# A change to a kernel

A Trainium2 kernel in raw Bass. Each change is traced through the code before it is run; then its result is given, and at the end why.

## The inputs

The reference program's inputs, by name, type and shape:

~~~text
L0_attn_hidden_states: float32 [2, 512, 512]
L0_attn_Wq: float32 [512, 4096]
L0_attn_bq: float32 [4096]
L0_attn_Wk: float32 [512, 4096]
L0_attn_bk: float32 [4096]
L0_attn_Wv: float32 [512, 4096]
L0_attn_bv: float32 [4096]
L0_attn_Wo: float32 [4096, 512]
L0_attn_bo: float32 [512]
L0_attn_gq: float32 [4096]
L0_attn_gk: float32 [4096]
L0_ffn_W_base: float32 [512, 512]
L0_ffn_b_base: float32 [512]
L0_ffn_W_gate: float32 [8, 512]
L0_ffn_W_thr: float32 [1, 512]
L0_ffn_b_thr: float32 [1]
L0_ffn_A: float32 [8, 16, 512]
L0_ffn_B: float32 [8, 512, 16]
~~~

## The kernel

This version passes the check below. Parts that the changes do not touch are left out, as marked.

~~~python
from contextlib import ExitStack
import concourse.bass as bass
from concourse import mybir
F32 = mybir.dt.float32
F32R = mybir.dt.float32r
F16 = mybir.dt.float16
ALU = mybir.AluOpType
ACT = mybir.ActivationFunctionType
AX = mybir.AxisListType
P = 128
def build(nc, x, w_qk, w_v, w_o, tables, bo, w_base, w_in, b_t, b_base, b_thr, out):
    NT = x.shape[0]
    D = x.shape[2]
    C = D // P
    HEADS = w_qk.shape[0]
    INNER = HEADS * P
    PAIRS = HEADS // 2
    TB = NT // 2
    S = TB * P
    TOK = NT * P
    E = 8
    R = P // E
    IN = P + E + 1
    WIDE = 2 * P
    LN_EPS, RMS_EPS = 1e-5, 1e-6
    SCORE_SCALE = float(P) ** -0.5
    assert C == TB == 4 and S == 512
    BY_BATCH = [(par, g) for b in range(2) for par in range(2) for g in (2 * b, 2 * b + 1)]
    q_k_scratch = nc.dram_tensor("q_k_scratch", [HEADS, P, 2, TOK], F32, kind="Internal").ap()
    with ExitStack() as ctx:
        def sb(name, shape, dt=F32, stack=ctx):
            return stack.enter_context(nc.sbuf_tensor(name, shape, dt))
        def sem(name):
            return ctx.enter_context(nc.semaphore(name))
        ps = ctx.enter_context(nc.psum_tensor("ps", [P, 8, 512], F32))
        SCORE, YB, VB, OB = 0, 4, 6, 7
        P_UP, V_DOWN = 2.0 ** 14, 2.0 ** -14
        X = (0, 1, 2, 3, 2, 3, 6, 7)
        Z = ((4, 5, 6, 7), (7, 2, 3, 6))
        HIDDEN = (2, 0)
        BASE = ((0, 1, 4, 5), (4, 5, 6, 7))
        HW = (6, 2)
        y = sb("y", [P, NT, D])
        xh = sb("xh", [P, C, TOK], F32R)
        xl = sb("xl", [P, C, TOK], F32R)
        ident = sb("ident", [P, P])
        ones = sb("ones", [P, P])
        tab = sb("tab", [P, 5, HEADS])
        wv_stage = sb("wv_stage", [P, C, 2 * P])
        wv_hi = sb("wv_hi", [P, 2, C, 2 * P], F32R)
        wv_lo = sb("wv_lo", [P, 2, C, 2 * P], F32R)
        wo_stage = sb("wo_stage", [P, 2, D])
        bt_hi = sb("bt_hi", [P, D], F32R)
        bt_lo = sb("bt_lo", [P, D], F32R)
        thr_bias = sb("thr_bias", [P, 1])
        stats = sb("stats", [P, 4, NT, 6])
        mv = sb("mv", [P, 4, NT, 2])
        var_eps = sb("var_eps", [P, 4, NT])
        rstd = sb("rstd", [P, 4, NT])
        nmr = sb("nmr", [P, 4, NT])
        sq_eps = sb("sq_eps", [P, 2 * NT])
        q_k_bias = sb("q_k_bias", [P, 2, 2])
        v_bias = sb("v_bias", [P, 2, 1])
        minus_half = sb("minus_half", [P, 2 * NT])
        rms = sb("rms", [P, 2 * NT])
        neg_max = sb("neg_max", [P, 2, TB])
        row_sum = sb("row_sum", [P, 2, TB])
        row_rec = sb("row_rec", [P, 2, TB])
        row_inv = sb("row_inv", [P, 2, TB])
        sb("step_to_128", [P, 24])
        with ExitStack() as a_only:
            wa_stage = sb("wa_stage", [P, 2, 2, C, P], F32, a_only)
            wa_hi = sb("wa_hi", [P, 2, 2, C, P], F32R, a_only)
            wa_lo = sb("wa_lo", [P, 2, 2, C, P], F32R, a_only)
            qk_out = sb("qk_out", [P, 2, 2, TOK], F32, a_only)
            squares = sb("squares", [P, 2, 2, TOK], F32, a_only)
            acc = sb("acc", [P, 2, TOK], F32, a_only)
        vh = sb("vh", [P, NT, 2 * P], F32R)
        vl = sb("vl", [P, NT, 2 * P], F32R)
        oth = sb("oth", [P, 2, TOK], F32R)
        otl = sb("otl", [P, 2, TOK], F32R)
        pth = sb("pth", [P, TB, S], F32R)
        ptl = sb("ptl", [P, TB, S], F32R)
        wo_hi = sb("wo_hi", [P, 2, 2, D], F32R)
        wo_lo = sb("wo_lo", [P, 2, 2, D], F32R)
        qk_in = sb("qk_in", [P, 4, 2, S])
        qk_hi = sb("qk_hi", [P, 2, 2, S], F32R)
        qk_lo = sb("qk_lo", [P, 2, 2, S], F32R)
        rms_row = sb("rms_row", [P, 2, TOK])
        z = sb("z", [P, TB, S])
        pair_q = sb("pair_q", [P, 2, TB, S], F16)
        pair_k = sb("pair_k", [P, 2, TB, TB, P], F16)
        def factors(b, w):
            return rms_row[:, w, b * S:(b + 1) * S]
        wb_hi = wv_hi[:, :, :, :].rearrange("p a c n -> p (a c n)").rearrange("p (c n) -> p c n", c=C)
        wb_lo = wv_lo[:, :, :, :].rearrange("p a c n -> p (a c n)").rearrange("p (c n) -> p c n", c=C)
        in_hi = wo_hi[:, 0].rearrange("p h n -> p (h n)")[:, 0:w_in.shape[1]]
        in_lo = wo_lo[:, 0].rearrange("p h n -> p (h n)")[:, 0:w_in.shape[1]]
        wb_stage = rms_row[:, :, :].rearrange("p w n -> p (w n)").rearrange("p (c n) -> p c n", c=C)
        in_stage = wo_stage[:, :, :].rearrange("p h n -> p (h n)")[:, 0:w_in.shape[1]]
        bt_stage = wv_stage[:, 2:4, :].rearrange("p a n -> p (a n)")
        last_pth = qk_hi[:, :, :, :].rearrange("p a w n -> p (a w) n")
        last_ptl = qk_lo[:, :, :, :].rearrange("p a w n -> p (a w) n")
        x_again = qk_in[:, :, :, :].rearrange("p a w n -> p (a w) n")
        hw = rms_row[:, 0, :].rearrange("p (b n) -> p b n", b=2)
        hw_hi, hw_lo = pth, ptl
        bb = wv_stage[:, 0:2, :].rearrange("p a n -> p (a n)")
        g_e = sb("g_e", [P, NT, E])
        g_p = ones[:, 0:NT * E].rearrange("p (t e) -> p t e", e=E)
        g_w = ones[:, NT * E:2 * NT * E].rearrange("p (t e) -> p t e", e=E)
        g_s = tab[:, 0:3, :].rearrange("p a h -> p (a h)")[:, 0:10 * NT].rearrange("p (k t) -> p k t", t=NT)
        x_loaded = [sem(f"x_loaded{t}") for t in range(NT)]
        tab_loaded = sem("tab_loaded")
        const_ready = sem("const_ready")
        stats_ready = sem("stats_ready")
        mv_ready = sem("mv_ready")
        chain = sem("chain")
        nmr_ready = sem("nmr_ready")
        var_ready = sem("var_ready")
        rstd_ready = sem("rstd_ready")
        x_normed = [sem("x_normed0"), sem("x_normed1")]
        x_turned = sem("x_turned")
        xh_ready = sem("xh_ready")
        xl_ready = sem("xl_ready")
        wa_loaded = [sem("wa_loaded0"), sem("wa_loaded1")]
        wa_hi_ready = sem("wa_hi_ready")
        wa_lo_ready = sem("wa_lo_ready")
        qk_product = sem("qk_product")
        bias_ready = sem("bias_ready")
        sq_ready = sem("sq_ready")
        qk_out_ready = sem("qk_out_ready")
        acc_ready = sem("acc_ready")
        stored = [sem("stored0"), sem("stored1")]
        col_sums = sem("col_sums")
        rms_ready = sem("rms_ready")
        diag_ready = sem("diag_ready")
        rms_spread = sem("rms_spread")
        rms_row_ready = sem("rms_row_ready")
        y_set = sem("y_set")
        wv_loaded = sem("wv_loaded")
        wo_loaded = sem("wo_loaded")
        wv_hi_ready = sem("wv_hi_ready")
        wv_lo_ready = sem("wv_lo_ready")
        wo_hi_ready = sem("wo_hi_ready")
        wo_lo_ready = sem("wo_lo_ready")
        qk_loaded = [sem(f"qk_loaded{s}") for s in range(4)]
        qk_scaled = sem("qk_scaled")
        qk_hi_ready = sem("qk_hi_ready")
        qk_lo_ready = sem("qk_lo_ready")
        scores_ready = sem("scores_ready")
        max_ready = sem("max_ready")
        exp_ready = sem("exp_ready")
        rec_ready = sem("rec_ready")
        inv_ready = sem("inv_ready")
        high_ready = sem("high_ready")
        low_ready = sem("low_ready")
        turn_begun = sem("turn_begun")
        high_turned = sem("high_turned")
        low_turned = sem("low_turned")
        pth_begun = sem("pth_begun")
        pth_ready = sem("pth_ready")
        ptl_ready = sem("ptl_ready")
        v_product = sem("v_product")
        vh_ready = sem("vh_ready")
        vl_ready = sem("vl_ready")
        y_product = sem("y_product")
        o_product = sem("o_product")
        oth_ready = sem("oth_ready")
        otl_ready = sem("otl_ready")
        y_added = sem("y_added")
        ffn_loaded = sem("ffn_loaded")
        ffn_hi_ready = sem("ffn_hi_ready")
        ffn_lo_ready = sem("ffn_lo_ready")
        bb_loaded = sem("bb_loaded")
        x_reloaded = sem("x_reloaded")
        y_normed = sem("y_normed")
        x_added = sem("x_added")
        z_ready = [sem("z_ready0"), sem("z_ready1")]
        z_turned = sem("z_turned")
        zh_ready = sem("zh_ready")
        zl_ready = sem("zl_ready")
        hidden_ready = sem("hidden_ready")
        gate_in = sem("gate_in")
        gate_exp = sem("gate_exp")
        hw_ready = sem("hw_ready")
        hw_turned = sem("hw_turned")
        hw_hi_ready = sem("hw_hi_ready")
        hw_lo_ready = sem("hw_lo_ready")
        ffn_product = sem("ffn_product")
        ffn_read = sem("ffn_read")
        ffn_normed = sem("ffn_normed")
        out_ready = [sem("out_ready0"), sem("out_ready1")]
        out_stored = sem("out_stored")
        def f32(ap):
            return ap.bitcast(F32)
        block = ctx.enter_context(nc.Block())
        @block.sync
        def _(sp):
            def load_wa(h, par):
                return sp.dma_start(wa_stage[:, par], w_qk[bass.ds(h, 1)].rearrange(
                    "a p w c n -> p (a w) c n")).then_inc(wa_loaded[par], 16)
            for t in range(TB):
                sp.dma_start(y[:, t, :], x[t]).then_inc(x_loaded[t], 16)
            load_wa(0, 0)
            load_wa(1, 1)
            sp.dma_start(tab[:, :, :], tables).then_inc(tab_loaded, 16)
            for t in range(TB, NT):
                sp.dma_start(y[:, t, :], x[t]).then_inc(x_loaded[t], 16)
            sp.dma_start(wv_stage[:, :, :], w_v[0]).then_inc(wv_loaded, 16)
            sp.dma_start(wo_stage[:, :, :], w_o[0]).then_inc(wo_loaded, 16)
            sp.wait_ge(x_turned, NT)
            for t in range(NT):
                sp.dma_start(y[:, t, :], bo).then_inc(y_set, 16)
            def phase_a(i, by_batch=False, last=False):
                for par in range(2):
                    if not last:
                        sp.wait_ge(wa_lo_ready, 2 * i + par + 1)
                        load_wa(2 * i + 2 + par, par)
                    sp.wait_ge(qk_out_ready, 8 * i + (6 + 2 * par if by_batch else 4 * par + 4))
                    sp.dma_start(q_k_scratch[bass.ds(2 * i + par, 1)].rearrange("a p w n -> p (a w) n"),
                                 qk_out[:, par]).then_inc(stored[par], 16)
            phase_a(0, by_batch=True)
            with sp.Fori(1, PAIRS - 1) as i:
                phase_a(i)
            def load_qk(pair, s):
                src = q_k_scratch[bass.ds(2 * pair + s % 2, 1), :, :, (s // 2) * S:(s // 2 + 1) * S]
                sp.dma_start(qk_in[:, s], src.rearrange("a p w n -> p (a w) n")).then_inc(qk_loaded[s], 16)
            sp.wait_ge(stored[0], 16 * (PAIRS - 1))
            sp.wait_ge(stored[1], 16 * (PAIRS - 1))
            for s in range(4):
                load_qk(0, s)
            sp.wait_ge(wv_lo_ready, 2)
            sp.dma_start(wv_stage[:, :, :], w_v[1]).then_inc(wv_loaded, 16)
            phase_a(PAIRS - 1, by_batch=True, last=True)
            sp.wait_ge(stored[0], 16 * PAIRS)
            sp.wait_ge(stored[1], 16 * PAIRS)
            def step(p, s, first=False, weights=True, more=True):
                n = 4 * p + s
                if more:
                    sp.wait_ge(qk_lo_ready, n + 1)
                    load_qk(p + 1, s)
                    if s == 1:
                        sp.wait_ge(wo_lo_ready, 2 * p + 2)
                        sp.dma_start(wo_stage[:, :, :], w_o[bass.ds(p + 1, 1)].rearrange(
                            "a p h n -> p (a h) n")).then_inc(wo_loaded, 16)
                    if s == 3 and weights:
                        sp.wait_ge(wv_lo_ready, 2 * p + 4)
                        sp.dma_start(wv_stage[:, :, :], w_v[bass.ds(p + 2, 1)].rearrange(
                            "a p c n -> p (a c) n")).then_inc(wv_loaded, 16)
                sp.wait_ge(high_ready, 4 * n + 4)
                if not (first and s == 0):
                    sp.wait_ge(pth_ready, n)
                sp.sem_inc(turn_begun, 1)
                sp.dma_start_transpose(pair_k[:, 0].rearrange("p i k q -> p (i k) q"),
                                       pair_q[:, 0].rearrange("p i k -> p (i k)")).then_inc(high_turned, 16)
                sp.wait_ge(low_ready, 4 * n + 4)
                if not (first and s == 0):
                    sp.wait_ge(ptl_ready, n)
                sp.sem_inc(turn_begun, 1)
                sp.dma_start_transpose(pair_k[:, 1].rearrange("p i k q -> p (i k) q"),
                                       pair_q[:, 1].rearrange("p i k -> p (i k)")).then_inc(low_turned, 16)
            for s in range(4):
                step(0, s, first=True)
            with sp.Fori(1, PAIRS - 2) as p:
                for s in range(4):
                    step(p, s)
            for s in range(4):
                step(PAIRS - 2, s, weights=False)
            step(PAIRS - 1, 0, more=False)
            step(PAIRS - 1, 1, more=False)
            sp.wait_ge(qk_scaled, 4 * PAIRS)
            sp.dma_start(wb_stage, w_base).then_inc(ffn_loaded, 16)
            sp.wait_ge(wo_lo_ready, 2 * PAIRS)
            sp.dma_start(in_stage, w_in).then_inc(ffn_loaded, 16)
            sp.wait_ge(wv_lo_ready, 2 * PAIRS)
            sp.dma_start(bt_stage, b_t).then_inc(ffn_loaded, 16)
# ... lines 277 to 288 left out
        def _(pool):
# ... lines 290 to 296 left out
            def inverse_root(dst, src, done):
                roots[0] += 1
                pool.wait_ge(var_ready, roots[0])
                pool.tensor_tensor(dst, src, minus_half[:, 0:src.shape[1]], ALU.pow).then_inc(done, 1)
            def ln_roots(stage, t, k):
                inverse_root(rstd[:, stage, t:t + k], var_eps[:, stage, t:t + k], rstd_ready)
# ... lines 303 to 306 left out
            def phase_a(i, first=False):
                for par in range(2):
                    h = 2 * i + par
                    pool.wait_ge(acc_ready, 2 * h + 4)
                    for w in range(2):
                        pool.wait_ge(sq_ready, 5 + 2 * par + w if first else 4 * h + 3 + w)
                        pool.tensor_tensor(acc[:, w, :], acc[:, w, :], squares[:, par, w, :],
                                           ALU.add).then_inc(acc_ready, 1)
            def split_weights(hi_ready, lo_ready, count, lo, stage, hi):
                pool.wait_ge(hi_ready, count)
                pool.tensor_tensor(lo, stage, f32(hi), ALU.subtract).then_inc(lo_ready, 1)
            def split_wv(pair, slot, c):
                split_weights(wv_hi_ready, wv_lo_ready, 2 * pair + c // 2 + 1,
                              wv_lo[:, slot, c:c + 2, :], wv_stage[:, c:c + 2, :], wv_hi[:, slot, c:c + 2, :])
            def split_wo(pair, slot, h):
                split_weights(wo_hi_ready, wo_lo_ready, 2 * pair + h + 1,
                              wo_lo[:, slot, h, :], wo_stage[:, h, :], wo_hi[:, slot, h, :])
# ... lines 324 to 328 left out
            def add_squares(pos):
                par, g = BY_BATCH[pos]
                w, cols = g % 2, slice(g // 2 * S, (g // 2 + 1) * S)
                pool.wait_ge(acc_ready, 2 * HEADS if pos < 2 else 2 * HEADS + pos - 1)
                pool.wait_ge(sq_ready, 8 * (PAIRS - 1) + pos + 1)
                pool.tensor_tensor(acc[:, w, cols], acc[:, w, cols], squares[:, par, w, cols],
                                   ALU.add).then_inc(acc_ready, 1)
            def rms_roots(b):
                cols = slice(NT * b, NT * b + NT)
                inverse_root(rms[:, cols], sq_eps[:, cols], rms_ready)
            def scale_qk(p, s):
                b = s // 2
                pool.wait_ge(qk_loaded[s], 16 * p + 16)
                pool.tensor_tensor(qk_in[:, s], qk_in[:, s], rms_row[:, :, b * S:(b + 1) * S],
                                   ALU.mult).then_inc(qk_scaled, 1)
            def low_qk(s, m):
                pool.wait_ge(qk_hi_ready, m + 1)
                pool.tensor_tensor(qk_lo[:, s % 2], qk_in[:, s], f32(qk_hi[:, s % 2]),
                                   ALU.subtract).then_inc(qk_lo_ready, 1)
            def prepare_qk(p, s, m):
                scale_qk(p, s)
                low_qk(s, m)
# ... lines 351 to 364 left out
            def high_pt(n, dst):
                pool.wait_ge(high_turned, 16 * n + 16)
                if dst is None:
                    pool.wait_ge(o_product, n)
                pool.sem_inc(pth_begun, 1)
                pool.tensor_copy((pth if dst is None else dst)[:, :, :].rearrange("p k (i q) -> p k i q", i=TB),
                                 pair_k[:, 0].rearrange("p i k q -> p k i q")).then_inc(pth_ready, 1)
            def step(p, s, par, turned=True, prepare=True, weights=True):
# ... lines 373 to 393 left out
            pool.wait_ge(high_turned, 16)
            pool.tensor_copy(pth[:, :, :].rearrange("p k (i q) -> p k i q", i=TB),
                             pair_k[:, 0].rearrange("p i k q -> p k i q")).then_inc(pth_ready, 1)
            low_qk(3, 3)
# ... lines 398 to 411 left out
            high_pt(4 * PAIRS - 2, None)
            high_pt(4 * PAIRS - 1, last_pth)
            pool.wait_ge(ffn_hi_ready, 3)
            pool.tensor_tensor(wb_lo, wb_stage, f32(wb_hi), ALU.subtract).then_inc(ffn_lo_ready, 1)
            pool.tensor_tensor(in_lo, in_stage, f32(in_hi), ALU.subtract).then_inc(ffn_lo_ready, 1)
            pool.tensor_tensor(bt_lo[:, :], bt_stage, f32(bt_hi[:, :]), ALU.subtract).then_inc(ffn_lo_ready, 1)
            def add_x(b):
                for t in range(TB * b + 1, TB * b + TB, 2):
                    pool.wait_ge(y_normed, t - b)
                    pool.tensor_tensor(y[:, t, :], y[:, t, :], x_again[:, t, :], ALU.add).then_inc(x_added, 1)
            def add_ffn(t):
                pool.wait_ge(ffn_normed, t + 1)
                pool.tensor_tensor(y[:, t, :], y[:, t, :], x_again[:, t, :], ALU.add).then_inc(out_ready[0], 1)
# ... lines 425 to 440 left out
        def _(act):
            def split_wa(par, count):
                act.wait_ge(wa_loaded[par], count)
                act.activation(wa_hi[:, par], wa_stage[:, par], ACT.Copy).then_inc(wa_hi_ready, 1)
            def norm_x(*tiles):
                for t in tiles:
                    act.wait_ge(nmr_ready, t // 2 + 1)
                    act.activation(y[:, t, :], y[:, t, :], ACT.Identity, bias=nmr[:, 0, t:t + 1],
                                   scale=rstd[:, 0, t:t + 1]).then_inc(x_normed[0], 1)
            def high_x(b):
                for t in range(TB * b, TB * b + TB):
                    act.wait_ge(x_turned, t + 1)
                    act.activation(xh[:, :, t * P:(t + 1) * P],
                                   ps[:, X[t], :].rearrange("p (c n) -> p c n", c=C), ACT.Copy).then_inc(xh_ready, 1)
# ... lines 455 to 461 left out
            def bias_columns(h, par):
                act.activation(q_k_bias[:, par, :], tab[:, 0:2, bass.ds(h, 1)].rearrange(
                    "p w a -> p (w a)"), ACT.Copy).then_inc(bias_ready, 1)
            def square(par, g, count):
                w, b = g % 2, g // 2
                act.wait_ge(qk_product, count)
                act.activation(squares[:, par, w, b * S:(b + 1) * S], ps[:, 4 * par + g, :],
                               ACT.Square, bias=q_k_bias[:, par, w:w + 1]).then_inc(sq_ready, 1)
# ... lines 470 to 478 left out
            def phase_a(i):
                for par in range(2):
                    split_wa(1 - par, 16 * (i + 1 + par))
                    bias_columns(2 * i + par, par)
                    act.wait_ge(bias_ready, 2 * i + par + 1)
                    act.wait_ge(acc_ready, 4 * i + 2 * par + 2)
                    for g in range(4):
                        square(par, g, 8 * i + 4 * par + g + 1)
            def split_wv(pair, slot, c):
                act.activation(wv_hi[:, slot, c:c + 2, :], wv_stage[:, c:c + 2, :],
                               ACT.Copy).then_inc(wv_hi_ready, 1)
            def split_wo(pair, slot, h):
                act.activation(wo_hi[:, slot, h, :], wo_stage[:, h, :], ACT.Copy).then_inc(wo_hi_ready, 1)
# ... lines 492 to 497 left out
            for pos, (par, g) in enumerate(BY_BATCH[0:7]):
# ... lines 499 to 502 left out
                square(par, g, 8 * (PAIRS - 1) + pos + 1)
            def evacuate_v(item, tile, bank):
                act.wait_ge(v_product, item)
                act.activation(vh[:, tile:tile + 2, :], ps[:, bank, :].rearrange("p (t n) -> p t n", t=2),
                               ACT.Copy, scale=V_DOWN).then_inc(vh_ready, 1)
            def prepare_qk(s, m):
                act.wait_ge(qk_scaled, m + 1)
                act.activation(qk_hi[:, s % 2], qk_in[:, s], ACT.Copy).then_inc(qk_hi_ready, 1)
            def spread(b, banks):
                for w in range(2):
                    act.wait_ge(rms_spread, 2 * b + w + 1)
                    act.activation(factors(b, w), ps[:, banks[w], :],
                                   ACT.Copy).then_inc(rms_row_ready, 1)
# ... lines 516 to 526 left out
            def evacuate_o(s, n, bank=OB):
                act.wait_ge(o_product, n + 1)
                sl, b = s % 2, s // 2
                act.activation(oth[:, sl, b * S:(b + 1) * S], ps[:, bank, :], ACT.Identity,
                               bias=v_bias[:, sl, :]).then_inc(oth_ready, 1)
            def exponentials(n, sl, i):
                act.wait_ge(max_ready, 4 * n + i + 1)
                act.activation(ps[:, SCORE + i, :], ps[:, SCORE + i, :], ACT.Exp, bias=neg_max[:, sl, i:i + 1],
                               accum_out=row_sum[:, sl, i:i + 1]).then_inc(exp_ready, 1)
            def high_halves(n, sl, i, first=False):
                if i == 0:
                    act.wait_ge(inv_ready, n + 1)
                    if not first:
                        act.wait_ge(high_turned, 16 * n)
                act.activation(pair_q[:, 0, i, :], ps[:, SCORE + i, :], ACT.Identity,
                               scale=row_inv[:, sl, i:i + 1]).then_inc(high_ready, 1)
            def v_bias_column(h, sl, n):
                act.activation(v_bias[:, sl, :], tab[:, 4, bass.ds(h, 1)], ACT.Copy).then_inc(bias_ready, 1)
                act.wait_ge(bias_ready, HEADS + n + 1)
# ... lines 546 to 562 left out
            def wo_part(pair, slot, h, used):
                def one():
                    act.wait_ge(wo_loaded, 16 * pair + 16)
                    if used is not None:
                        act.wait_ge(y_product, used)
                    split_wo(pair, slot, h)
                return one
            def wv_part(pair, slot, c):
                def one():
                    act.wait_ge(wv_loaded, 16 * pair + 16)
                    split_wv(pair, slot, c)
                return one
            def nothing():
                pass
            def first_wo():
                act.wait_ge(wo_loaded, 16)
                split_wo(0, 0, 0)
                split_wo(0, 0, 1)
            def pair_of_heads(p, par):
                step(p, 0, wo_part(p, par, 1, 8 * p - 8))
                step(p, 1, wv_part(p + 1, 1 - par, 0))
                step(p, 2, wv_part(p + 1, 1 - par, 2))
                step(p, 3, wo_part(p + 1, 1 - par, 0, 8 * p))
# ... lines 586 to 600 left out
            def ffn_weights():
                act.wait_ge(ffn_loaded, 16 * 4)
                act.activation(wb_hi, wb_stage, ACT.Copy).then_inc(ffn_hi_ready, 1)
                act.activation(bt_hi[:, :], bt_stage, ACT.Copy).then_inc(ffn_hi_ready, 1)
                act.wait_ge(y_product, 8 * PAIRS - 8)
                act.activation(in_hi, in_stage, ACT.Copy).then_inc(ffn_hi_ready, 1)
            def norm_y(b):
                act.wait_ge(nmr_ready, 5 + 2 * b)
                for t in range(TB * b + 1, TB * b + TB):
                    act.activation(y[:, t, :], y[:, t, :], ACT.Identity, bias=nmr[:, 1, t:t + 1],
                                   scale=rstd[:, 1, t:t + 1]).then_inc(y_normed, 1)
            def make_z(b):
                act.wait_ge(nmr_ready, 6 + 2 * b)
                for k in range(0, TB, 2):
                    t = TB * b + k
                    if b:
                        act.wait_ge(z_turned, k + 1)
                    act.activation(z[:, k, :], y[:, t, :], ACT.Identity, bias=nmr[:, 2, t:t + 1],
                                   scale=rstd[:, 2, t:t + 1]).then_inc(z_ready[0], 1)
            def high_z(b, tiles):
                for t in (TB * b + k for k in tiles):
                    act.wait_ge(z_turned, t + 1)
                    act.activation(xh[:, :, t * P:(t + 1) * P],
                                   ps[:, Z[b][t % TB], :].rearrange("p (c n) -> p c n", c=C),
                                   ACT.Copy).then_inc(zh_ready, 1)
            def gate_exps(b):
                gb = slice(TB * b, TB * b + TB)
                act.wait_ge(gate_in, 2 * b + 1)
                act.activation(g_e[:, gb, :], g_e[:, gb, :], ACT.Exp).then_inc(gate_exp, 1)
                act.wait_ge(gate_in, 2 * b + 2)
                act.activation(g_s[:, 1, gb], g_s[:, 0, gb], ACT.Exp, scale=-1.0).then_inc(gate_exp, 1)
            def high_hw(b):
                act.wait_ge(hw_turned, b + 1)
                act.activation(hw_hi[:, b, :], ps[:, HW[b], :], ACT.Copy).then_inc(hw_hi_ready, 1)
            def norm_ffn(t, count):
                act.wait_ge(nmr_ready, count)
                act.activation(x_again[:, t, :], x_again[:, t, :], ACT.Identity, bias=nmr[:, 3, t:t + 1],
                               scale=rstd[:, 3, t:t + 1]).then_inc(ffn_normed, 1)
            LAST = 4 * PAIRS - 1
# ... lines 640 to 658 left out
        def _(pe):
            def three(outp, lhs, rhs, first, last):
                pe.matmul(outp, lhs[0], rhs[0], start=first, stop=False)
                pe.matmul(outp, lhs[0], rhs[1], start=False, stop=False)
                return pe.matmul(outp, lhs[1], rhs[0], start=False, stop=last)
            pe.wait_ge(const_ready, 4)
            def turn_x(b):
                for t in range(TB * b, TB * b + TB):
                    pe.wait_ge(x_normed[t % 2], t // 2 + 1)
                    for c in range(C):
                        ins = pe.transpose(ps[:, X[t], c * P:(c + 1) * P], y[:, t, c * P:(c + 1) * P], ident[:, :])
                    ins.then_inc(x_turned, 1)
            def q_or_k(par, g):
                w, b = g % 2, g // 2
                cols = slice(b * S, (b + 1) * S)
                for c in range(C):
                    ins = three(ps[:, 4 * par + g, :], (wa_hi[:, par, w, c], wa_lo[:, par, w, c]),
                                (xh[:, c, cols], xl[:, c, cols]), c == 0, c == C - 1)
                ins.then_inc(qk_product, 1)
# ... lines 678 to 687 left out
            def phase_a(i):
                for par in range(2):
                    pe.wait_ge(wa_lo_ready, 2 * i + par + 1)
                    for g in range(4):
                        q_or_k(par, g)
            with pe.Fori(1, PAIRS - 1) as i:
                phase_a(i)
            def v_item(slot, tile, bank):
                for k in range(2):
                    cols = slice((tile + k) * P, (tile + k + 1) * P)
                    for c in range(C):
                        ins = three(ps[:, bank, 2 * P * k:2 * P * (k + 1)], (xh[:, c, cols], xl[:, c, cols]),
                                    (wv_hi[:, slot, c], wv_lo[:, slot, c]), c == 0, c == C - 1)
                ins.then_inc(v_product, 1)
            def column_sums(b, bank):
                for w in range(2):
                    for t in range(TB):
                        col = NT * b + TB * w + t
                        tok = slice((TB * b + t) * P, (TB * b + t + 1) * P)
                        ins = pe.matmul(ps[:, bank, col:col + 1], acc[:, w, tok], ones[:, 0:1],
                                        start=True, stop=True)
                ins.then_inc(col_sums, 1)
            def spread(b, banks):
                for w in range(2):
                    pe.wait_ge(diag_ready, 2 * b + w + 1)
                    pe.matmul(ps[:, banks[w], :], ones[:, :], factors(b, w),
                              start=True, stop=True).then_inc(rms_spread, 1)
# ... lines 715 to 733 left out
            pe.wait_ge(vl_ready, 1)
            def y_item(slot, tile, bank):
                cols = slice(tile * P, (tile + 1) * P)
                for h in range(2):
                    ins = three(ps[:, bank, :], (oth[:, h, cols], otl[:, h, cols]),
                                (wo_hi[:, slot, h, :], wo_lo[:, slot, h, :]), h == 0, h == 1)
                ins.then_inc(y_product, 1)
            def scores(n, sl, first=False):
                for i in range(TB):
                    if not first:
                        pe.wait_ge(low_ready, 4 * n - 3 + i)
                    rows = slice(i * P, (i + 1) * P)
                    three(ps[:, SCORE + i, :], (qk_hi[:, sl, 0, rows], qk_lo[:, sl, 0, rows]),
                          (qk_hi[:, sl, 1, :], qk_lo[:, sl, 1, :]), True, True).then_inc(scores_ready, 1)
            def attend(n, sl, b, bank=OB, turned=None):
                pe.wait_ge(pth_ready, n + 1)
                pe.wait_ge(ptl_ready, n + 1)
                high, low = turned or (pth, ptl)
                d = slice(sl * P, (sl + 1) * P)
                for k in range(TB):
                    ins = three(ps[:, bank, :], (vh[:, TB * b + k, d], vl[:, TB * b + k, d]),
                                (high[:, k, :], low[:, k, :]), k == 0, k == TB - 1)
                ins.then_inc(o_product, 1)
# ... lines 757 to 764 left out
            def values(p, s, par, n):
                pair, slot = (p + 1, 1 - par) if s == 3 else (p, par)
                pe.wait_ge(wv_lo_ready, 2 * pair + 2)
                pe.wait_ge(vl_ready, n + 1)
                v_item(slot, 2 * ((s + 1) % 4), VB)
            def step(p, s, par):
                n = 4 * p + s
                pe.wait_ge(qk_lo_ready, n + 1)
                scores(n, s % 2)
                values(p, s, par, n)
                rows(p, s, par, n)
                attend(n - 1, (s - 1) % 2, (s - 1) % 4 // 2)
# ... lines 777 to 805 left out
            N = 4 * PAIRS - 2
# ... lines 807 to 824 left out
            pe.wait_ge(y_added, 2 * N - 3)
            attend(N + 1, 1, 1, bank=VB, turned=(last_pth, last_ptl))
            pe.wait_ge(otl_ready, N + 2)
            pe.wait_ge(y_added, 2 * N)
            for t in range(TB):
                y_item(1, TB + t, SCORE + t)
            def turn_z(b, tiles):
                for k in tiles:
                    pe.wait_ge(z_ready[k % 2], 2 * b + k // 2 + 1)
                    for c in range(C):
                        ins = pe.transpose(ps[:, Z[b][k], c * P:(c + 1) * P],
                                           z[:, k, c * P:(c + 1) * P], ident[:, :])
                    ins.then_inc(z_turned, 1)
            def hidden(b):
                for k in range(TB):
                    t = TB * b + k
                    pe.wait_ge(zl_ready, t + 1)
                    cols = slice(t * P, (t + 1) * P)
                    half = slice(WIDE * (k % 2), WIDE * (k % 2 + 1))
                    for c in range(C):
                        rhs = slice(c * IN, c * IN + WIDE)
                        ins = three(ps[:, HIDDEN[b] + k // 2, half], (xh[:, c, cols], xl[:, c, cols]),
                                    (in_hi[:, rhs], in_lo[:, rhs]), c == 0, c == C - 1)
                ins.then_inc(hidden_ready, 1)
            def base(b, k, parts=range(C)):
                cols = slice((TB * b + k) * P, (TB * b + k + 1) * P)
                for c in parts:
                    three(ps[:, BASE[b][k], :], (xh[:, c, cols], xl[:, c, cols]),
                          (wb_hi[:, c, :], wb_lo[:, c, :]), c == 0, False)
            def turn_hw(b):
                pe.wait_ge(hw_ready, b + 1)
                for k in range(TB):
                    ins = pe.transpose(ps[:, HW[b], k * P:(k + 1) * P], hw[:, b, k * P:(k + 1) * P], ident[:, :])
                ins.then_inc(hw_turned, 1)
            def experts(b, k):
                pe.wait_ge(hw_lo_ready, b + 1)
                cols = slice(k * P, (k + 1) * P)
                three(ps[:, BASE[b][k], :], (hw_hi[:, b, cols], hw_lo[:, b, cols]), (bt_hi[:, :], bt_lo[:, :]),
                      False, True).then_inc(ffn_product, 1)
            turn_z(0, range(TB))
            pe.wait_ge(ffn_lo_ready, 3)
            pe.wait_ge(y_added, 2 * N + TB)
            hidden(0)
            for k in range(TB):
                base(0, k)
            turn_hw(0)
            turn_z(1, (0, 1, 2))
            for k in range(TB):
                experts(0, k)
            turn_z(1, (3,))
            pe.wait_ge(ffn_read, 2)
            hidden(1)
            pe.wait_ge(ffn_read, TB)
            for k in range(3):
                base(1, k)
            turn_hw(1)
            base(1, 3, range(C // 2))
            for k in range(3):
                experts(1, k)
            base(1, 3, range(C // 2, C))
            experts(1, 3)
        @block.vector
        def _(dve):
            links, measured, roots = [0], [0], [0]
            def link(ins):
                links[0] += 1
                ins.then_inc(chain, 1)
                dve.wait_ge(chain, links[0])
            def tile_stats(src, stage, t):
                dve.bn_stats(stats[:, stage, t, :], src[:, t, :]).then_inc(stats_ready, 1)
            def tile_moments(stage, t):
                measured[0] += 1
                dve.wait_ge(stats_ready, measured[0])
                dve.bn_aggr(mv[:, stage, t, :], stats[:, stage, t, :]).then_inc(mv_ready, 1)
            def moments(src, stage, tiles, before=None):
                for j, t in enumerate(tiles):
                    if before:
                        before(t)
                    tile_stats(src, stage, t)
                    if j:
                        tile_moments(stage, tiles[j - 1])
                tile_moments(stage, tiles[-1])
            def variances(stage, t, k):
                tiles = slice(t, t + k)
                dve.wait_ge(mv_ready, measured[0])
                dve.tensor_scalar(var_eps[:, stage, tiles], mv[:, stage, tiles, 1], LN_EPS, None,
                                  ALU.add).then_inc(var_ready, 1)
            def wait_roots():
                roots[0] += 1
                dve.wait_ge(rstd_ready, roots[0])
            def offsets(stage, t, k):
                tiles = slice(t, t + k)
                wait_roots()
                dve.scalar_tensor_tensor(out=nmr[:, stage, tiles], in0=mv[:, stage, tiles, 0], scalar=-1.0,
                                         in1=rstd[:, stage, tiles], op0=ALU.mult,
                                         op1=ALU.mult).then_inc(nmr_ready, 1)
            def low_wa(par):
                dve.tensor_tensor(wa_lo[:, par], wa_stage[:, par], f32(wa_hi[:, par]),
                                  ALU.subtract).then_inc(wa_lo_ready, 1)
            def norm_x(b):
                for t in (TB * b, TB * b + 2):
                    moments(y, 0, (t, t + 1), before=lambda t: dve.wait_ge(x_loaded[t], 16))
                    variances(0, t, 2)
                for t in (TB * b + 1, TB * b + 3):
                    offsets(0, t - 1, 2)
                    dve.tensor_scalar(y[:, t, :], y[:, t, :], mv[:, 0, t, 0:1], rstd[:, 0, t:t + 1],
                                      ALU.subtract, ALU.mult).then_inc(x_normed[1], 1)
            def low_x(b):
                for t in range(TB * b, TB * b + TB):
                    dve.wait_ge(xh_ready, t + 1)
                    cols = slice(t * P, (t + 1) * P)
                    dve.tensor_tensor(xl[:, :, cols], ps[:, X[t], :].rearrange("p (c n) -> p c n", c=C),
                                      f32(xh[:, :, cols]), ALU.subtract).then_inc(xl_ready, 1)
            norm_x(0)
            dve.wait_ge(wa_hi_ready, 1)
            low_wa(0)
            low_x(0)
            dve.wait_ge(wa_hi_ready, 2)
            low_wa(1)
            norm_x(1)
            dve.wait_ge(tab_loaded, 16)
            def store_qk(par, g, h, count):
                w, b = g % 2, g // 2
                dve.wait_ge(sq_ready, count)
                dve.tensor_scalar(qk_out[:, par, w, b * S:(b + 1) * S], ps[:, 4 * par + g, :],
                                  tab[:, w, bass.ds(h, 1)], tab[:, 2 + w, bass.ds(h, 1)],
                                  ALU.add, ALU.mult).then_inc(qk_out_ready, 1)
            for pos, (par, g) in enumerate(BY_BATCH):
                store_qk(par, g, par, pos + 1)
                if pos == 2:
                    low_x(1)
                if pos == 5:
                    dve.wait_ge(wa_hi_ready, 3)
                    low_wa(0)
            def phase_a(i):
                for par in range(2):
                    h = 2 * i + par
                    dve.wait_ge(wa_hi_ready, h + 2)
                    low_wa(1 - par)
                    dve.wait_ge(stored[par], 16 * i)
                    for g in range(4):
                        store_qk(par, g, h, 4 * h + g + 1)
            with dve.Fori(1, PAIRS - 1) as i:
                phase_a(i)
            def mean_squares(b, bank):
                cols = slice(NT * b, NT * b + NT)
                dve.wait_ge(col_sums, b + 1)
                dve.tensor_scalar(sq_eps[:, cols], ps[:, bank, cols], 1.0 / INNER, RMS_EPS,
                                  ALU.mult, ALU.add).then_inc(var_ready, 1)
            def diagonals(b):
                dve.wait_ge(rms_ready, b + 1)
                for w in range(2):
                    for k in range(TB):
                        col = NT * b + TB * w + k
                        ins = dve.tensor_scalar(factors(b, w)[:, k * P:(k + 1) * P], ident[:, :],
                                                rms[:, col:col + 1], 1.0 if w else SCORE_SCALE,
                                                ALU.mult, ALU.mult)
                    ins.then_inc(diag_ready, 1)
            dve.wait_ge(wa_hi_ready, HEADS)
            low_wa(1)
            for pos, (par, g) in enumerate(BY_BATCH):
                if pos == 0 or pos == 2:
                    dve.wait_ge(stored[par], 16 * (PAIRS - 1))
                store_qk(par, g, HEADS - 2 + par, 8 * (PAIRS - 1) + pos + 1)
                if pos == 4:
                    mean_squares(0, 0)
                    diagonals(0)
            def split_v(item, tile, bank):
                dve.wait_ge(vh_ready, item)
                dve.scalar_tensor_tensor(out=vl[:, tile:tile + 2, :],
                                         in0=ps[:, bank, :].rearrange("p (t n) -> p t n", t=2), scalar=V_DOWN,
                                         in1=f32(vh[:, tile:tile + 2, :]), op0=ALU.mult,
                                         op1=ALU.subtract).then_inc(vl_ready, 1)
            split_v(1, 0, 1)
            mean_squares(1, 2)
            diagonals(1)
            split_v(2, 2, OB)
            dve.wait_ge(y_set, 16 * NT)
            def add_y(count, tile, bank):
                dve.wait_ge(y_product, count)
                return dve.tensor_tensor(y[:, tile, :], y[:, tile, :], ps[:, bank, :], ALU.add)
            def evacuate_o(h, s, n, bank=OB):
                sl, b = s % 2, s // 2
                cols = slice(b * S, (b + 1) * S)
                dve.wait_ge(oth_ready, n + 1)
                dve.scalar_tensor_tensor(out=otl[:, sl, cols], in0=ps[:, bank, :],
                                         scalar=tab[:, 4, bass.ds(h, 1)], in1=f32(oth[:, sl, cols]),
                                         op0=ALU.add, op1=ALU.subtract).then_inc(otl_ready, 1)
            def maximum(n, sl, i):
                dve.wait_ge(scores_ready, 4 * n + i + 1)
                dve.tensor_reduce(neg_max[:, sl, i:i + 1], ps[:, SCORE + i, :], AX.X, ALU.max,
                                  negate=True).then_inc(max_ready, 1)
            def inverses(n, sl):
                dve.wait_ge(exp_ready, 4 * n + 4)
                dve.reciprocal(row_rec[:, sl, :], row_sum[:, sl, :]).then_inc(rec_ready, 1)
                dve.wait_ge(rec_ready, n + 1)
                dve.tensor_scalar(row_inv[:, sl, :], row_rec[:, sl, :], P_UP, None,
                                  ALU.mult).then_inc(inv_ready, 1)
            def low_halves(n, sl, i, first=False):
                dve.wait_ge(high_ready, 4 * n + i + 1)
                if i == 0 and not first:
                    dve.wait_ge(low_turned, 16 * n)
                dve.scalar_tensor_tensor(out=pair_q[:, 1, i, :], in0=ps[:, SCORE + i, :],
                                         scalar=row_inv[:, sl, i:i + 1],
                                         in1=pair_q[:, 0, i, :], op0=ALU.mult,
                                         op1=ALU.subtract).then_inc(low_ready, 1)
            def low_pt(n, dst=None):
                dve.wait_ge(low_turned, 16 * n + 16)
                dve.tensor_copy((ptl if dst is None else dst)[:, :, :].rearrange("p k (i q) -> p k i q", i=TB),
                                pair_k[:, 1].rearrange("p i k q -> p k i q")).then_inc(ptl_ready, 1)
            def add_rows(p, s, n):
                for k in range(2):
                    add_y(2 * n - 5 + k, 2 * ((s + 1) % 4) + k, YB + k).then_inc(y_added, 1)
            def step(p, s, first=False, turned=True, output=True, value=True, rows=True):
                n = 4 * p + s
                sl = s % 2
                for i in range(TB):
                    maximum(n, sl, i)
                    if i == 1 and output:
                        evacuate_o(2 * p + sl if s >= 2 else 2 * p - 2 + sl, (s - 2) % 4, n - 2)
                inverses(n, sl)
                if turned:
                    low_pt(n - 1)
                for i in range(TB):
                    low_halves(n, sl, i, first)
                if value:
                    split_v(n + 2, 2 * ((s + 1) % 4), VB)
                if rows:
                    add_rows(p, s, n)
            step(0, 0, first=True, turned=False, output=False, value=False, rows=False)
            step(0, 1, output=False, rows=False)
            step(0, 2, rows=False)
            step(0, 3)
            for s in range(4):
                step(1, s)
            with dve.Fori(2, PAIRS - 1) as p:
                for s in range(4):
                    step(p, s)
            step(PAIRS - 1, 0)
            step(PAIRS - 1, 1)
            def add_x(t):
                if t % 2:
                    dve.wait_ge(x_added, t // 2 + 1)
                else:
                    if t % TB:
                        dve.wait_ge(y_normed, t - t // TB)
                    else:
                        link(dve.tensor_scalar(y[:, t, :], y[:, t, :], mv[:, 1, t, 0:1], rstd[:, 1, t:t + 1],
                                               ALU.subtract, ALU.mult))
                    dve.wait_ge(x_reloaded, 16 * NT)
                    link(dve.tensor_tensor(y[:, t, :], y[:, t, :], x_again[:, t, :], ALU.add))
            def make_z(b):
                for k in range(1, TB, 2):
                    t = TB * b + k
                    if b:
                        dve.wait_ge(z_turned, k + 1)
                    dve.tensor_scalar(z[:, k, :], y[:, t, :], mv[:, 2, t, 0:1], rstd[:, 2, t:t + 1],
                                      ALU.subtract, ALU.mult).then_inc(z_ready[1], 1)
            def low_z(k, b):
                t = TB * b + k
                dve.wait_ge(zh_ready, t + 1)
                cols = slice(t * P, (t + 1) * P)
                dve.tensor_tensor(xl[:, :, cols], ps[:, Z[b][k], :].rearrange("p (c n) -> p c n", c=C),
                                  f32(xh[:, :, cols]), ALU.subtract).then_inc(zl_ready, 1)
            def both(b):
                return ps[:, HIDDEN[b]:HIDDEN[b] + 2, :].rearrange("p j (i n) -> p (j i) n", n=WIDE)
            def over_experts(b, k):
                return g_s[:, k, TB * b:TB * b + TB].unsqueeze(2).broadcast_to([P, TB, E])
            def gate_arguments(b):
                gb = slice(TB * b, TB * b + TB)
                dve.wait_ge(hidden_ready, b + 1)
                link(dve.tensor_reduce(g_s[:, 2, gb], both(b)[:, :, P:P + E], AX.X, ALU.max))
                dve.tensor_tensor(g_e[:, gb, :], both(b)[:, :, P:P + E], over_experts(b, 2),
                                  ALU.subtract).then_inc(gate_in, 1)
                dve.tensor_scalar(g_s[:, 0, gb], both(b)[:, :, P + E], thr_bias[:, 0:1], None,
                                  ALU.add).then_inc(gate_in, 1)
            def gates(b):
                gb = slice(TB * b, TB * b + TB)
                dve.wait_ge(gate_exp, 2 * b + 2)
                dve.tensor_scalar(g_s[:, 5, gb], g_s[:, 1, gb], 8.0, 8.0, ALU.mult, ALU.add)
                link(dve.tensor_reduce(g_s[:, 3, gb], g_e[:, gb, :], AX.X, ALU.add))
                dve.reciprocal(g_s[:, 6, gb], g_s[:, 5, gb])
                link(dve.reciprocal(g_s[:, 4, gb], g_s[:, 3, gb]))
                link(dve.tensor_tensor(g_p[:, gb, :], g_e[:, gb, :], over_experts(b, 4), ALU.mult))
                link(dve.tensor_tensor(g_w[:, gb, :], g_p[:, gb, :], over_experts(b, 6), ALU.subtract))
                link(dve.tensor_scalar(g_p[:, gb, :], g_w[:, gb, :], 0.0, 2.0, ALU.max, ALU.mult))
                link(dve.tensor_reduce(g_s[:, 7, gb], g_p[:, gb, :], AX.X, ALU.add))
                link(dve.tensor_scalar(g_s[:, 8, gb], g_s[:, 7, gb], 0.0, None, ALU.is_equal))
                link(dve.scalar_tensor_tensor(out=g_s[:, 9, gb], in0=g_s[:, 7, gb], scalar=0.5,
                                              in1=g_s[:, 8, gb], op0=ALU.mult, op1=ALU.add))
                link(dve.reciprocal(g_s[:, 7, gb], g_s[:, 9, gb]))
                link(dve.tensor_tensor(g_w[:, gb, :], g_p[:, gb, :], over_experts(b, 7), ALU.mult))
                dve.tensor_tensor(hw[:, b, :].rearrange("p (t e r) -> p t e r", e=E, r=R),
                                  both(b)[:, :, 0:P].rearrange("p t (e r) -> p t e r", r=R),
                                  g_w[:, gb, :].unsqueeze(3).broadcast_to([P, TB, E, R]),
                                  ALU.mult).then_inc(hw_ready, 1)
            def low_hw(b):
                dve.wait_ge(hw_hi_ready, b + 1)
                dve.tensor_tensor(hw_lo[:, b, :], ps[:, HW[b], :], f32(hw_hi[:, b, :]),
                                  ALU.subtract).then_inc(hw_lo_ready, 1)
            def add_bias(t):
                dve.wait_ge(ffn_product, t + 1)
                return dve.tensor_tensor(x_again[:, t, :], ps[:, BASE[t // TB][t % TB], :], bb, ALU.add)
            def add_ffn(t):
                dve.wait_ge(ffn_normed, t + 1)
                dve.tensor_tensor(y[:, t, :], y[:, t, :], x_again[:, t, :], ALU.add).then_inc(out_ready[1], 1)
            N = 4 * PAIRS - 2
            step(PAIRS - 1, 2, rows=False)
            for i in range(TB):
                maximum(N + 1, 1, i)
                if i == 1:
                    evacuate_o(HEADS - 1, 1, N - 1)
            inverses(N + 1, 1)
            low_pt(N)
            for i in range(TB):
                low_halves(N + 1, 1, i)
            added = 2 * N - 6
            for tile, bank in ((6, YB), (7, YB + 1), (0, VB), (1, SCORE), (2, SCORE + 1), (3, SCORE + 2)):
                added += 1
                add_y(added, tile, bank).then_inc(y_added, 1)
            dve.wait_ge(y_added, added - 3)
            tile_stats(y, 1, 0)
            low_pt(N + 1, last_ptl)
            dve.wait_ge(y_added, added)
            for t in range(1, TB):
                tile_stats(y, 1, t)
            for t in range(TB):
                tile_moments(1, t)
            variances(1, 0, TB)
            evacuate_o(HEADS - 2, 2, N)
            evacuate_o(HEADS - 1, 3, N + 1, bank=VB)
            offsets(1, 0, TB)
            moments(y, 2, (0, 2, 1, 3), before=add_x)
            variances(2, 0, TB)
            for t in range(TB, TB + 2):
                add_y(added + t - TB + 1, t, SCORE + t - TB).then_inc(y_added, 1)
            offsets(2, 0, TB)
            make_z(0)
            for t in range(TB + 2, NT):
                add_y(added + t - TB + 1, t, SCORE + t - TB).then_inc(y_added, 1)
            dve.wait_ge(y_added, added + TB)
            moments(y, 1, range(TB, NT), before=lambda t: low_z(t - TB, 0))
# ... lines 1167 to 1200 left out
            dve.scalar_tensor_tensor(out=y[:, t, :], in0=x_again[:, t, :], scalar=rstd[:, 3, t:t + 1],
                                     in1=y[:, t, :], op0=ALU.mult, op1=ALU.add).then_inc(out_ready[1], 1)
def kernel(L0_attn_hidden_states, L0_attn_Wq, L0_attn_bq, L0_attn_Wk, L0_attn_bk, L0_attn_Wv, L0_attn_bv,
           L0_attn_Wo, L0_attn_bo, L0_attn_gq, L0_attn_gk, L0_ffn_W_base, L0_ffn_b_base, L0_ffn_W_gate,
# ... lines 1205 to 1209 left out
    D, C = x.shape[-1], x.shape[-1] // P
    inner = L0_attn_Wq.shape[1]
    heads = inner // P
    def by_head(w, n):
        return np.asarray(w).reshape(C, P, inner // n, n).transpose(2, 1, 0, 3)
    def chunks(w):
        return np.asarray(w).reshape(C, P, -1).transpose(1, 0, 2)
    def columns(v):
        return np.asarray(v).reshape(heads, P).T
    def on_all(v):
        return np.broadcast_to(np.asarray(v), (P, v.shape[0]))
# ... lines 1221 to 1240 left out
    aps = [nc.dram_tensor(name, a.shape, mybir.dt.from_np(a.dtype), kind="ExternalInput").ap()
           for name, a in arrays.items()]
    out = nc.dram_tensor("out", arrays["x"].shape, F32, kind="ExternalOutput").ap()
# ... lines 1244 to 1247 left out
~~~

## The check

Each version is built for the chip and then run in the instruction-level simulator with its race detector on. The run must end, and the outputs must be finite and agree with the reference within bounds. A version can fail by a data race, a semaphore race, a deadlock, NaN or inf, wrong values, a read of memory that it has not written, or a refusal by the build. The simulator fills memory that was never written with NaN and refuses most reads of bytes that still belong to an earlier tile.

## Change 1, to the kernel above

~~~diff
--- before.py
+++ after.py
@@ -75,12 +75,12 @@
             qk_out = sb("qk_out", [P, 2, 2, TOK], F32, a_only)
             squares = sb("squares", [P, 2, 2, TOK], F32, a_only)
             acc = sb("acc", [P, 2, TOK], F32, a_only)
-        vh = sb("vh", [P, NT, 2 * P], F32R)
-        vl = sb("vl", [P, NT, 2 * P], F32R)
+        vh = sb("vh", [P, NT, 2 * P], F16)
+        vl = sb("vl", [P, NT, 2 * P], F16)
         oth = sb("oth", [P, 2, TOK], F32R)
         otl = sb("otl", [P, 2, TOK], F32R)
-        pth = sb("pth", [P, TB, S], F32R)
-        ptl = sb("ptl", [P, TB, S], F32R)
+        pth = sb("pth", [P, TB, S], F16)
+        ptl = sb("ptl", [P, TB, S], F16)
         wo_hi = sb("wo_hi", [P, 2, 2, D], F32R)
         wo_lo = sb("wo_lo", [P, 2, 2, D], F32R)
         qk_in = sb("qk_in", [P, 4, 2, S])
@@ -99,11 +99,11 @@
         wb_stage = rms_row[:, :, :].rearrange("p w n -> p (w n)").rearrange("p (c n) -> p c n", c=C)
         in_stage = wo_stage[:, :, :].rearrange("p h n -> p (h n)")[:, 0:w_in.shape[1]]
         bt_stage = wv_stage[:, 2:4, :].rearrange("p a n -> p (a n)")
-        last_pth = qk_hi[:, :, :, :].rearrange("p a w n -> p (a w) n")
-        last_ptl = qk_lo[:, :, :, :].rearrange("p a w n -> p (a w) n")
+        last_pth = sb("lph",[P,TB,S],F16)
+        last_ptl = sb("lpl",[P,TB,S],F16)
         x_again = qk_in[:, :, :, :].rearrange("p a w n -> p (a w) n")
         hw = rms_row[:, 0, :].rearrange("p (b n) -> p b n", b=2)
-        hw_hi, hw_lo = pth, ptl
+        hw_hi=sb("hwh",[P,2,S],F32R); hw_lo=sb("hwl",[P,2,S],F32R)
         bb = wv_stage[:, 0:2, :].rearrange("p a n -> p (a n)")
         g_e = sb("g_e", [P, NT, E])
         g_p = ones[:, 0:NT * E].rearrange("p (t e) -> p t e", e=E)
@@ -993,7 +993,7 @@
                 dve.wait_ge(vh_ready, item)
                 dve.scalar_tensor_tensor(out=vl[:, tile:tile + 2, :],
                                          in0=ps[:, bank, :].rearrange("p (t n) -> p t n", t=2), scalar=V_DOWN,
-                                         in1=f32(vh[:, tile:tile + 2, :]), op0=ALU.mult,
+                                         in1=vh[:, tile:tile + 2, :], op0=ALU.mult,
                                          op1=ALU.subtract).then_inc(vl_ready, 1)
             split_v(1, 0, 1)
             mean_squares(1, 2)
~~~

### Trace

1. The diff, hunk by hunk.
   - Hunk 1: `vh`, `vl`, `pth` and `ptl` go from F32R to F16. Their shapes and places in the allocation order stay.
   - Hunk 2: `last_pth` and `last_ptl` stop being views of `qk_hi` and `qk_lo` and become new F16 buffers `lph` and `lpl`. `hw_hi` and `hw_lo` stop aliasing `pth` and `ptl` and become F32R buffers `hwh` and `hwl`, [P,2,S].
   - Hunk 3: `split_v` reads `in1=vh[...]` without the F32 bitcast.
   - No semaphore, wait or PSUM bank is edited.

2. Operand types. Does any matmul now mix F16 with F32R? `attend` takes `(vh, vl)` against `(high, low)`, which is `pth, ptl` or `last_pth, last_ptl`; all four are F16. `experts` takes `hw_hi, hw_lo` (F32R) against `bt_hi, bt_lo` (F32R). `high_pt` and `low_pt` copy F16 `pair_k` into F16. `split_v` reads F16 `vh`, which matches the dropped bitcast. The printed lines are consistent; the left-out lines of `kernel`, `rows` and `step` are not judged.

3. Space per partition, with C=TB=4, NT=8, S=512, TOK=1024, D=512.
   - `y`, `xh`, `xl`: 3 × 16384 = 49152. `ident`, `ones`: 1024.
   - `wv_stage` 4096, `wv_hi` and `wv_lo` 16384, `wo_stage` 4096, `bt_hi` and `bt_lo` 4096.
   - `tab` is 20 × HEADS; with HEADS = 32 it is 640. The small buffers add about 1.9 KiB, `step_to_128` among them.
   - The prefix is thus about 81408 bytes.
   - Old suffix: `vh, vl, oth, otl, pth, ptl, wo_hi, wo_lo` are 8 × 8192 = 65536. `qk_in` is 16384; `qk_hi, qk_lo, rms_row, z, pair_q, pair_k` are 6 × 8192 = 49152; `g_e` is 256. The total is about 212736.
   - The Trainium skill's SBUF page gives about 208 KiB usable, that is 212992.
   - New: four buffers shrink by 4096 each, −16384; `lph, lpl, hwh, hwl` add 4 × 4096 = +16384. The sum is unchanged, so a refusal for space does not follow.

4. The sum is unchanged, but the addresses are not. `wa_stage … acc` are allocated in `with ExitStack() as a_only:`, which closes before `vh` is allocated, so the later buffers lie over those bytes. Offsets from the start of that region, in bytes:
   - `wa_stage` 0–8192, `wa_hi` 8192–16384, `wa_lo` 16384–24576, `qk_out` 24576–40960, `squares` 40960–57344, `acc` 57344–65536.
   - Old: `vh` 0, `vl` 8192, `oth` 16384, `otl` 24576, `pth` 32768, `ptl` 40960, `wo_hi` 49152, `wo_lo` 57344–65536, then `qk_in` at 65536. So `qk_in` began exactly where phase A's buffers end.
   - New: `vh` 0–4096, `vl` 4096–8192, `oth` 8192–16384, `otl` 16384–24576, `pth` 24576–28672, `ptl` 28672–32768, `wo_hi` 32768–40960, `wo_lo` 40960–49152, `qk_in` 49152–65536.
   - `qk_in[:, 0]` and `qk_in[:, 1]` (4096 bytes each) therefore cover `squares[:, 1]`, and `qk_in[:, 2]` and `qk_in[:, 3]` cover `acc`.

5. Is `qk_in` written only after phase A has finished with `squares` and `acc`? The sync queue has:
   - `sp.wait_ge(stored[0], 16 * (PAIRS - 1))` and the same for `stored[1]`, then `for s in range(4): load_qk(0, s)`, and only later `phase_a(PAIRS - 1, by_batch=True, last=True)`.
   - `stored` at 16·(PAIRS−1) means that the stores of pairs 0 to PAIRS−2 have landed. The last pair of heads has not been stored, and nothing here waits on `acc_ready`, `sq_ready` or `col_sums`.
   - `load_qk(0, s)` reads heads 0 and 1 from the scratch, which suffices for its source; its destination was free only under the old layout.

6. What touches those bytes at that time?
   - ACT, in the last pair: `for pos, (par, g) in enumerate(BY_BATCH[0:7])` calls `square(par, g, 8 * (PAIRS - 1) + pos + 1)`, which writes `squares[:, par, w, ...]`. For par = 1 (pos 2, 3, 6) that is under `qk_in[:, 0:2]`. Its printed wait is on `qk_product`; lines 499 to 502 are left out, and the load's semaphore `qk_loaded` has no printed wait on ACT.
   - Pool: `add_squares(pos)` reads `squares[:, par, w, cols]` and reads and writes `acc[:, w, cols]`, waiting on `acc_ready` and `sq_ready` only. At pos 0 it needs `acc_ready` of 2·HEADS, which is the sum over every earlier pair, held in `acc`.
   - PE: `column_sums` reads `acc[:, w, tok]` as the operand of `ps[:, bank, col:col + 1]`, later still.
   - The loads are DMAs; the skill's DMA page says that an order comes from the completion semaphore, and the engines are independent. No increment from these `acc` and `squares` accesses reaches the sync queue before `load_qk(0, s)`, and the only printed wait on `qk_loaded` is `scale_qk` on Pool.
   - `load_qk(0, 2)` thus writes over the running sum in `acc` with nothing ordering it against `add_squares` and `column_sums`. This is a race on SBUF, with corrupted sums as its data effect.

7. Could the moved `wo_hi` and `wo_lo` race too? `wo_hi` now lies over `qk_out[:, 1]` and `wo_lo` over `squares[:, 0]`. `split_wo(0, 0, 0)` writes `wo_hi` after `wo_loaded`; where `first_wo` is called is left out, so this stays unjudged.

8. Numbers. `evacuate_v` scales by 2^-14 into F16, where a value near 1 lands near 6e-5, the edge of F16's normal range, with spacing 2^-24; a residual below 2^-25 rounds to zero in `vl`. The error in v is then up to 2^-11, where F32R pairs kept far more. The check's bounds are not printed, so wrong values are possible but later than step 6.

9. Deadlock: no wait count moved, and `last_pth` having its own buffer removes a reuse of `qk_hi`. No cycle arises here.

10. Weighing. The build should succeed on the printed lines. The first fault met is the load of `qk_in` over live `squares` and `acc` at the end of phase A, with no semaphore between them on any schedule; the race detector should report it before values are compared. F16 underflow in `vl` ranks second, and a build objection in an unseen line third. The forecast is a data race.

Verdict before the run: it fails with a data race (chance of passing: 4 in 100).

### Result

The version failed with a data race.

~~~text
RaceCondition: Single-core race (core 0)
WRITE(qk_in) without proper synchronization with prior op READ(squares) which is Pool instruction #74, but this WRITE is only synchronized with Pool instructions through #71. The current op is SDMA packets on HWDGE queue of SP (qSPDynamicHW) engines 0,1,2,3,4,5,6,7,8,9,10,11,12,13,14,15 (#81 on engine 0).
Prior Instruction I-469 :  PL TensorTensor wait:S[sq_ready]>=R[Pool_tmp_466] out=[dt.float32@acc_set:[[2048, 128], [1, 1024]]] in=[dt.float32@acc_set:[[2048, 128], [1, 1024]], dt.float32@squares_set+2048:[[4096, 128], [1, 1024]]] op=AluOpType.add  update:S[acc_ready]++1
Current Instruction I-129 :  SP DMACopy wait:S[stored1]>=240 out=[dt.float32@qk_in_set:[[4096, 128], [512, 2], [1, 512]]] in=[dt.float32@q_k_scratch_set:[[1024, 256], [1, 1], [1, 512]]] queue=qSPDynamicHW mode=Copy oob_is_err=True cce_op=AluOpType.bypass single_packet=False ant_dge_precooked=False  update:S[qk_loaded0]+=16
~~~

## Trying a fix

Steps 4 to 6 found it: `qk_loaded0` marks `load_qk(0, 0)`, `stored1` at 240 gives PAIRS = 16, and `squares_set+2048` is `squares[:, 1, 0]`, read by Pool's looped `phase_a`. Allocating the four new buffers beside the halved ones restores every old offset; step 8's scale is rebalanced too.

~~~diff
--- before.py
+++ after.py
@@ -35,5 +35,5 @@
         ps = ctx.enter_context(nc.psum_tensor("ps", [P, 8, 512], F32))
         SCORE, YB, VB, OB = 0, 4, 6, 7
-        P_UP, V_DOWN = 2.0 ** 14, 2.0 ** -14
+        P_UP, V_DOWN = 2.0 ** 4, 2.0 ** -4
         X = (0, 1, 2, 3, 2, 3, 6, 7)
         Z = ((4, 5, 6, 7), (7, 2, 3, 6))
@@ -77,9 +77,13 @@
             acc = sb("acc", [P, 2, TOK], F32, a_only)
         vh = sb("vh", [P, NT, 2 * P], F16)
+        hw_hi = sb("hwh", [P, 2, S], F32R)
         vl = sb("vl", [P, NT, 2 * P], F16)
+        hw_lo = sb("hwl", [P, 2, S], F32R)
         oth = sb("oth", [P, 2, TOK], F32R)
         otl = sb("otl", [P, 2, TOK], F32R)
         pth = sb("pth", [P, TB, S], F16)
+        last_pth = sb("lph", [P, TB, S], F16)
         ptl = sb("ptl", [P, TB, S], F16)
+        last_ptl = sb("lpl", [P, TB, S], F16)
         wo_hi = sb("wo_hi", [P, 2, 2, D], F32R)
         wo_lo = sb("wo_lo", [P, 2, 2, D], F32R)
@@ -100,9 +104,6 @@
         in_stage = wo_stage[:, :, :].rearrange("p h n -> p (h n)")[:, 0:w_in.shape[1]]
         bt_stage = wv_stage[:, 2:4, :].rearrange("p a n -> p (a n)")
-        last_pth = sb("lph",[P,TB,S],F16)
-        last_ptl = sb("lpl",[P,TB,S],F16)
         x_again = qk_in[:, :, :, :].rearrange("p a w n -> p (a w) n")
         hw = rms_row[:, 0, :].rearrange("p (b n) -> p b n", b=2)
-        hw_hi=sb("hwh",[P,2,S],F32R); hw_lo=sb("hwl",[P,2,S],F32R)
         bb = wv_stage[:, 0:2, :].rearrange("p a n -> p (a n)")
         g_e = sb("g_e", [P, NT, E])
~~~

Each halved buffer and its 4096-byte neighbour fill the old 8192 bytes, so `qk_in` again starts at 65536, past `acc`, and the total is unchanged. The new buffers are written only near the end. The factors still multiply to one; 2^-4 lets `vl` keep residuals that 2^-14 rounds away, while small probabilities lose some bits. The unprinted bounds remain the main risk, then a use in a left-out line. Chance of passing: 83 in 100.

The patched version passed the check.

The race is gone, so the run confirms the address cause; the patched version was not run on a chip. The patch cures the fault and gives up no overlap and no part of the change. The patched version changed the `P_UP, V_DOWN` line along with the layout, so its gain is not shown.

## Why change 1 failed

The rule, from the message: a write into bytes that another engine still reads must be ordered after that read by semaphores, directly or by way of other engines, whatever names the buffers carry. Before the change the addresses protected these lines: `qk_in` started past `acc`, so the early loads needed no wait on the readers of `squares` and `acc`. A chip can be harmed (not run): nothing keeps `load_qk(0, 2)` and `load_qk(0, 3)` from overwriting the sums in `acc` before `column_sums` reads them.

The trace in hindsight. The forecast was right. Steps 4 and 5 decided it: the new address of `qk_in`, and a load gated only by `stored`.

Step 6 named the last pair's `add_squares` as reader of `squares`; the reported reader is an earlier full-width add. Both are unordered with the load. Step 5 looked only at the last pair: `stored` follows DVE's `store_qk`, which waits on `sq_ready` and not on Pool's add, so the store of a head does not show that its squares have been added.

The 240 in the message confirms the HEADS = 32 that step 3 assumed.

The patched version changed the scale along with the layout, so its pass does not show whether step 8's loss of bits would fail the check. Step 7's doubt, resting on the left-out call of `first_wo`, is gone there, since `wo_hi` and `wo_lo` return to their old addresses.

To carry over. When a change of dtype or shape resizes buffers allocated over a closed stack's bytes, recompute the offset of every later buffer, not only the total, and check that the first writes into each, by a DMA or an engine, are ordered after every read and write of the old bytes now beneath it.
